# A change to a kernel

A Trainium2 kernel in raw Bass. Each change is traced through the code before it is run; then its result is given, and at the end why.

## The inputs

From the reference program:

~~~python
kernel_name = 'mk_flamingo_gated_d4_seqx_r8_2e169e'
~~~

The reference program's inputs, by name, type and shape:

~~~text
x: float32 [16, 56, 256]
ctx_2048: float32 [16, 1500, 256]
mask_BxSxS2_ff0: float32 [16, 56, 1500]
mask_1xSxS2_ff0: float32 [1, 56, 1500]
g_xattn: float32 [4]
g_ffn: float32 [4]
L0_ffn_w_gate_up: float32 [1408, 256]
L0_ffn_w_down: float32 [256, 704]
L1_xattn_Wq: float32 [256, 256]
L1_xattn_Wg: float32 [256, 256]
L1_xattn_bg: float32 [256]
L1_xattn_Wkv: float32 [512, 256]
L1_xattn_Wo: float32 [256, 256]
L1_ffn_ln1_w: float32 [256]
L1_ffn_ln2_w: float32 [256]
L1_ffn_Wq: float32 [256, 4096]
L1_ffn_Wk: float32 [256, 512]
L1_ffn_Wv: float32 [256, 512]
L1_ffn_Wo: float32 [4096, 256]
L1_ffn_Wr: float32 [256, 32]
L1_ffn_expert_bias: float32 [32]
L1_ffn_Wg: float32 [32, 256, 128]
L1_ffn_Wu: float32 [32, 256, 128]
L1_ffn_Wd: float32 [32, 128, 256]
L1_ffn_Wsg: float32 [256, 128]
L1_ffn_Wsu: float32 [256, 128]
L1_ffn_Wsd: float32 [128, 256]
L2_xattn_wq: float32 [256, 256]
L2_xattn_bq: float32 [256]
L2_xattn_wk: float32 [256, 256]
L2_xattn_bk: float32 [256]
L2_xattn_wv: float32 [256, 256]
L2_xattn_bv: float32 [256]
L2_xattn_wo: float32 [256, 256]
L2_xattn_bo: float32 [256]
L2_ffn_W_fc: float32 [1024, 256]
L2_ffn_W_proj: float32 [256, 1024]
L3_xattn_Wq: float32 [256, 2048]
L3_xattn_bq: float32 [2048]
L3_xattn_Wk: float32 [256, 512]
L3_xattn_bk: float32 [512]
L3_xattn_Wv: float32 [256, 512]
L3_xattn_bv: float32 [512]
L3_xattn_Wo: float32 [2048, 256]
L3_xattn_qn_w: float32 [128]
L3_xattn_kn_w: float32 [128]
L3_ffn_expert_bias: float32 [8]
L3_ffn_gate_w: float32 [8, 256]
L3_ffn_w1: float32 [8, 128, 256]
L3_ffn_w2: float32 [8, 256, 128]
L3_ffn_w3: float32 [8, 128, 256]
L3_ffn_sw1: float32 [128, 256]
L3_ffn_sw2: float32 [256, 128]
L3_ffn_sw3: float32 [128, 256]
~~~

## The kernel

This version passes the check below. Parts that the changes do not touch are left out, as marked.

~~~python
from contextlib import ExitStack
import numpy as np
import concourse.bass as bass
from concourse import mybir
F32 = mybir.dt.float32
BF16 = mybir.dt.bfloat16
F32R = mybir.dt.float32r
ALU = mybir.AluOpType
ACT = mybir.ActivationFunctionType
AX = mybir.AxisListType
B, SQ, D, SK = 16, 56, 256, 1500
PAIRS = B // 2
SLOT = 64
KC = 125
NKC = SK // KC
THIRD = SK // 3
HEADS = 16
ROUND = 12582912.0
C_IDENT, C_HEAD, C_OMASK, C_KVMASK, C_KEEP0, C_ADD0, C_ADD1, C_COS, C_SIN, C_PAIR, C_END = np.cumsum(
    [0, 128, 8, 128, 136, SQ, SQ, SQ, SLOT, SLOT, 2]).tolist()
def constants():
    p = np.arange(128)
    c = np.zeros((128, C_END), np.float32)
    c[:, C_IDENT:C_IDENT + 128] = np.eye(128)
    c[:, C_HEAD:C_HEAD + 8] = 0.25 * (p[:, None] // 16 == np.arange(8)[None, :])
    c[:, C_PAIR:C_PAIR + 2] = 0.25 * (p[:, None] // 16 % 2 == np.arange(2)[None, :])
    c[:, C_OMASK:C_OMASK + 128] = ((p[:, None] % 32 >= 16) == (np.arange(128)[None, :] >= 64))
    c[:, C_KVMASK:C_KVMASK + 128] = (p[:, None] // 16 == p[None, :] // 16)
    c[:, C_KVMASK + 128:C_KVMASK + 136] = (p[:, None] // 16 == np.arange(8)[None, :])
    keep = np.arange(SQ)[None, :] <= (p % SLOT)[:, None]
    c[:, C_KEEP0:C_KEEP0 + SQ] = keep
    c[:, C_ADD0:C_ADD0 + SQ] = np.where(keep, 0.0, -10000.0)
    c[:, C_ADD1:C_ADD1 + SQ] = np.where(keep, 0.0, -1e9)
    inv = 1.0 / np.float32(10000.0) ** (np.arange(0, 128, 2, dtype=np.float32) / np.float32(128))
# ... lines 35 to 41 stand in the diff
        self.n = 0
    def __call__(self):
        self.n += 1
        return self.n
class Stage:
    def __init__(self, nc, ctx, name, sems, kept="", side=None):
        self.nc, self.ctx, self.name, self.side = nc, ctx, name, side
        self.sem = {}
# ... lines 50 to 53 left out
    def sb(self, name, shape, dt=F32):
        return self.ctx.enter_context(self.nc.sbuf_tensor(f"{self.name}_{name}", shape, dt, side=self.side))
# ... lines 56 to 60 left out
        for n, after in zip(nums, nums[1:] + [None]):
# ... lines 62 to 66 left out
class Ahead:
    def __init__(self, nc, ctx, name, weights, side=None):
        self.ctx = ctx
        self.st = Stage(nc, ctx, name, "weights_in", side=side)
# ... lines 71 to 73 left out
    def begin(self, sy):
        if not self.begun:
            for k, source in self.sources.items():
                dst = self.tensors[k]
                sy.dma_start(dst[:, :, :] if len(dst.shape) == 3 else dst[:, :], source).then_inc(self.st.sem["weights_in"], 16)
        self.begun = True
    def begin_part(self, sy, i):
        if i < len(self.sources):
            k = list(self.sources)[i]
            dst = self.tensors[k]
            sy.dma_start(dst[:, :, :] if len(dst.shape) == 3 else dst[:, :], self.sources[k]).then_inc(self.st.sem["weights_in"], 16)
# ... lines 85 to 115 left out
def again(row, times):
    return row.unsqueeze(1).to_broadcast([row.shape[0], times, row.shape[1]])
# ... lines 118 to 121 left out
    def __init__(self, st, i=""):
# ... lines 123 to 126 left out
def layernorm_start(v, s, step, ln, x_tile):
# ... lines 128 to 133 left out
    v.tensor_scalar(ln.var[:, :], ln.mv[:, 1:2], 1e-5, None, ALU.add).then_inc(s["var_ready"], 1)
# ... lines 135 to 144 left out
def transpose_pair(pe, out_bank, src, ident):
    pe.transpose(out_bank[:, 0:128], src[:, 0:128], ident)
    return pe.transpose(out_bank[:, 128:256], src[:, 128:256], ident)
def quantise_vector(v, s, step, src, scratch, q, scale, inv):
    v.tensor_reduce(scale, src, AX.X, ALU.max, apply_absolute_value=True).then_inc(s["v"], 1)
# ... lines 150 to 154 left out
    v.tensor_scalar(scratch, src, inv, ROUND, ALU.mult, ALU.add).then_inc(s["v"], 1)
# ... lines 156 to 176 left out
    def get(self, eng, key):
        j, n = self.where(key)
        eng.wait_ge(self.filled_sems[j], n + 1)
        return self.tiles[j], self.copied_sems[j]
# ... lines 181 to 183 left out
    def copied(self, eng, key):
        j, n = self.where(key)
        eng.wait_ge(self.copied_sems[j], n + 1)
def bank_sems(name, count):
    return " ".join(f"filled_{name}{j} copied_{name}{j}" for j in range(count))
def heads_plan(kind):
# ... lines 190 to 197 left out
    for g in range(groups + 2):
# ... lines 199 to 212 left out
        if kind == 0:
# ... lines 214 to 217 left out
            plan += soft("T", 0) + scores(2, 1) + front(3, "QB") + top + soft("T", 1) + soft("T", 2) + second + done + soft("T", 3)
            plan += back(1, "Y")
        else:
# ... lines 221 to 224 left out
            plan += weigh(2) + back(2, "Y3") + front(3, "Q2") + scores(1, 1) + front(2, "L") + soft("T", 0) + scores(2, 0) + front(3, "QT")
            if now and g % 2 and g // 2 + 1 < B:
                plan += [("K", (g // 2 + 1, 0))]
            plan += soft("T", 1) + front(3, "QH") + scores(2, 1) + soft("T", 2) + front(3, "QB") + top + [("K", (g // 2, 1))] * even
            plan += done + soft("T", 3) + [("V", (g // 2, 3, 6))] * even + back(1, "Y")
# ... lines 230 to 232 left out
def head_attention(nc, core, kind, w, gate):
    RING = 32
    with ExitStack() as ctx:
        st = Stage(nc, ctx, f"xh{kind}",
                   "load padded scales_done stored v w_ready w_high here high_done low_done q_high q_low keys_high "
                   "var_ready rstd_ready xn_ready q_ready q_rows neg_max exp_done weighed oT_ready divided added "
# ... lines 239 to 241 left out
        sb, tb, ob = Banks(st, "s", 4), Banks(st, "t", 3), Banks(st, "o", 1)
# ... lines 243 to 253 left out
        queries_high, queries_low = ([st.sb(f"{n}{i}", [128, 2, 2, 2, SLOT], F32R) for i in range(2)]
# ... lines 255 to 271 left out
        for op, at in plan:
# ... lines 273 to 284 left out
            if op == "T":
# ... lines 286 to 291 left out
        with ExitStack() as setup:
# ... lines 293 to 297 left out
            with nc.Block() as block:
                @block.sync
                def _(sy):
                    n = 0
                    def load(dst, src):
                        nonlocal n
                        n += 1
                        sy.dma_start(dst, src).then_inc(s["load"], 16)
                    if kind == 2:
# ... lines 307 to 309 left out
                        sy.sem_inc(s["w_ready"], 1)
# ... lines 311 to 316 left out
                    if kind == 2:
                        sy.wait_ge(s["scales_done"], 1)
                        sy.dma_start(w["scales"].rearrange("(k p) -> p k", p=128), w_scale[:, :],
                                     allow_slow_non_contiguous=True).then_inc(s["stored"], 16)
                        sy.wait_ge(s["stored"], 16)
                        sy.dma_start(sq_all[:, :], every_row(w["scales"][0:D])).then_inc(s["stored"], 16)
                        sy.dma_start(so_all[:, :], every_row(w["scales"][D:2 * D])).then_inc(s["stored"], 16)
                        sy.wait_ge(s["stored"], 48)
                @block.vector
                def _(v):
# ... lines 327 to 331 left out
                    else:
# ... lines 333 to 335 left out
                        for i, (src, k) in enumerate(((wq_row, 0), (wq_row, 1), (wo_row, 0), (wo_row, 1))):
                            if i:
                                v.wait_ge(s["filled_s0"], i)
                            quantise_vector(v, s, step, src[:, k, :], src[:, k, :], w_int[:, :],
                                            w_scale[:, i:i + 1], inv[:, 0:1])
                            v.wait_ge(s["q_ready"], i + 1)
                        v.sem_inc(s["scales_done"], 1)
# ... lines 343 to 365 left out
        with nc.Block() as block:
            @block.sync
            def _(sy):
                def context_here(b):
                    if b < B:
                        sy.wait_ge(s["ctx_in"], 16 * (b + 1))
                        sy.sem_inc(s["here"], 1)
                def rest(b):
                    if kind == 0:
                        sy.dma_start(values[b % 2][:, :, :], w["ctx"][b]).then_inc(s[f"values_in{b % 2}"], 16)
                    if kind == 2:
                        for r in (0, SLOT):
# ... lines 378 to 394 left out
            def _(pe):
# ... lines 396 to 449 left out
                def turn(m):
                    pe.wait_ge(s["exp_done"], m + 1)
# ... lines 452 to 510 left out
            def _(v):
                step = Tally()
                def masked(g, j, pair):
                    b = g // 2
                    for r in (2 * pair, 2 * pair + 1):
# ... lines 516 to 519 left out
                        if kind == 0:
                            add = mask[0][:, (j // 2) * THIRD:(j // 2 + 1) * THIRD]
                        else:
                            add = mask[b % 2][:, j * THIRD:(j + 1) * THIRD]
# ... lines 524 to 527 left out
                        v.tensor_tensor_reduce(soft[m % 8][:, j * THIRD:(j + 1) * THIRD], bank[:, 0:THIRD], add, 1.0, -3.0e38,
                                               ALU.add, ALU.max, tops[g % 2][:, r, j:j + 1]).then_inc(copied, 1)
# ... lines 530 to 534 left out
                def take_out(g):
# ... lines 536 to 546 left out
                    v.tensor_tensor(outT[:, half, b % 2 * SLOT:b % 2 * SLOT + SQ], o_cut[:, 0, :], o_cut[:, 1, :],
                                    ALU.add).then_inc(s["oT_ready"], 1)
                def scaled_product(key, all_scales, bias, sem):
# ... lines 550 to 553 left out
                    v.tensor_tensor(row[:, :], row[:, :], bias[:, :], ALU.add).then_inc(sem, 1)
                def divide(u):
                    v.wait_ge(s["exp_done"], 16 * u + 16)
# ... lines 557 to 571 left out
                def add_to(u):
                    tile = core.x[:, u, :]
                    v.scalar_tensor_tensor(out=tile, in0=row[:, :], scalar=core.gates[:, gate:gate + 1], in1=tile, op0=ALU.mult,
                                           op1=ALU.add).then_inc(s["added"], 1)
                for op, m in plan:
# ... lines 577 to 619 left out
                    elif op == "Y":
# ... lines 621 to 623 left out
                        else:
                            v.tensor_tensor(row[:, :], row[:, :], bv_all[:, :], ALU.add).then_inc(s["v"], 1)
# ... lines 626 to 632 left out
            def _(a):
                def copy_pair(key, dst, bf=False):
                    bank, copied = sb.get(a, key)
                    src = bank[:, 0:128].bitcast(BF16) if bf else bank[:, 0:D]
                    a.activation(dst[:, :, :].rearrange("p k n -> p (k n)"), src, ACT.Copy).then_inc(copied, 1)
                for op, m in plan:
# ... lines 639 to 669 left out
                    elif op == "E":
# ... lines 671 to 673 left out
                        a.activation(soft[m % 8][:, :], soft[m % 8][:, :], ACT.Exp, bias=neg_max[:, m % RING:m % RING + 1],
                                     accum_out=sums[:, m % RING:m % RING + 1]).then_inc(s["exp_done"], 1)
# ... lines 676 to 702 left out
def grouped_queries(nc, core, w, early, kept, queries_dram, parts, raw, ctx_high, ctx_low, mask):
    with ExitStack() as ctx:
        st = Stage(nc, ctx, "xq", "v made var_ready rstd_ready xn_ready w_high w_low squared summed norm_ready scaled "
                                  "q_high q_low stored0 stored1 ctx_in high_done low_done padded mask_in " + bank_sems("s", 4) + " " + bank_sems("t", 3), side="right")
        s = st.sem
        sb, tb = Banks(st, "s", 4), Banks(st, "t", 3)
# ... lines 709 to 726 left out
        with nc.Block() as block:
            @block.sync
            def _(sy):
                early.begin(sy)
                def third(j):
                    sy.dma_start(raw[:, :, :], w["ctxT"][0][:, :, j * THIRD:(j + 1) * THIRD]).then_inc(s["ctx_in"], 16)
# ... lines 733 to 741 left out
                for u in range(PAIRS):
                    sy.wait_ge(s["q_low"], 4 * u + 4)
                    if u >= 2:
                        sy.wait_ge(s[f"stored{u % 2}"], 64 * (u // 2))
                    for i, part in enumerate((high, low)):
                        for b in range(2):
                            sy.dma_start(queries_dram[i, 2 * u + b].rearrange("p (h q) -> p h q", h=HEADS),
                                         whole(part[u % 2][:, :, b * SLOT:(b + 1) * SLOT])).then_inc(s[f"stored{u % 2}"], 16)
                for i in range(2):
                    sy.wait_ge(s[f"stored{i}"], 32 * PAIRS)
# ... lines 752 to 777 left out
            def _(v):
# ... lines 779 to 782 left out
                for op, u in plan:
# ... lines 784 to 792 left out
                    elif op == "product":
# ... lines 794 to 797 left out
                        for i in range(4):
                            bank, copied = sb.get(v, ("q", u, i))
                            v.tensor_tensor(rows[u % 2][:, 4 * i:4 * i + 4, :].rearrange("p h d -> p (h d)"), bank[:, :],
                                            bq_all[:, i * 512:(i + 1) * 512], ALU.add).then_inc(copied, 1)
                        for i in range(4):
                            v.wait_ge(s["squared"], 4 * u + i + 1)
                            v.tensor_reduce(square_sum[u % 2][:, 4 * i:4 * i + 4], squares[i][:, :].rearrange("p (h d) -> p h d", h=4),
                                            AX.X, ALU.add).then_inc(s["summed"], 1)
                    elif op == "turn":
                        for i in range(4):
# ... lines 808 to 815 left out
                            v.sem_inc(sb_low, 1)
            @block.scalar
            def _(a):
                for j in range(3):
                    a.wait_ge(s["ctx_in"], 16 * (j + 1))
                    a.activation(ctx_high[:, :, j * THIRD:(j + 1) * THIRD], raw[:, :, :], ACT.Copy).then_inc(s["high_done"], 1)
# ... lines 822 to 824 left out
                for op, u in plan:
# ... lines 826 to 839 left out
                    elif op == "turn":
                        if u == 0:
                            a.wait_ge(s["made"], 1)
                        if u >= 2:
                            a.wait_ge(s[f"stored{u % 2}"], 64 * (u // 2))
# ... lines 845 to 849 left out
            def _(g):
                for j in range(3):
                    cols = slice(j * THIRD, (j + 1) * THIRD)
                    g.wait_ge(s["high_done"], j + 1)
                    g.tensor_tensor(ctx_low[:, :, cols], raw[:, :, :], whole(ctx_high[:, :, cols]), ALU.subtract).then_inc(s["low_done"], 1)
# ... lines 855 to 876 left out
def grouped_plan():
# ... lines 878 to 880 left out
    for m in range(8 * B):
        b, i = m // 8, m % 8
        to, last = (b + i // 4, 1 - i // 4), (b, i // 4)
# ... lines 884 to 893 left out
def grouped_attention(nc, core, w, gate, early, kept):
    RING = 32
    queries_dram = nc.dram_tensor("x3_queries", (2, B, 128, HEADS * SLOT), F32, kind="Internal").ap()
    with ExitStack() as ctx:
        weights = Stage(nc, ctx, "xgw", "unused")
        parts = {name: [weights.sb(f"{name}_{part}", [128, 2, 512], F32R) for part in ("high", "low")] for name in ("wk", "wv")}
        raw = weights.sb("raw", [128, 2, THIRD])
# ... lines 901 to 905 left out
        st = Stage(nc, ctx, "xg",
                   "made q_in0 q_in1 ctx_in high_done low_done squared summed norm_ready scaled keys_high "
                   "neg_max exp_done recip p_ready weighed "
                   + bank_sems("s", 4) + " " + bank_sems("t", 3) + " " + bank_sems("o", 1))
        s = st.sem
        sb, tb, ob = Banks(st, "s", 4), Banks(st, "t", 3), Banks(st, "o", 1)
# ... lines 912 to 927 left out
        for op, at in plan:
# ... lines 929 to 944 left out
        with nc.Block() as block:
# ... lines 946 to 1172 left out
            def _(g):
                for op, at in plan:
# ... lines 1175 to 1179 left out
                    elif op == "KS":
# ... lines 1181 to 1183 left out
                        g.tensor_scalar(total, total, 1.0 / 128, 1e-6, ALU.mult, ALU.add).then_inc(s["norm_ready"], 1)
# ... lines 1185 to 1191 left out
                    elif op == "N":
                        m, r = at, at % RING
                        g.wait_ge(s["exp_done"], m + 1)
                        g.tensor_tensor(recip[:, r:r + 1], sums[:, r:r + 1], core.minus_one[:, 0:1], ALU.pow).then_inc(s["recip"], 1)
                        g.wait_ge(s["recip"], m + 1)
                        g.tensor_tensor(soft[m % 3][:, :], soft[m % 3][:, :], recip[:, r:r + 1].to_broadcast([128, SK]),
                                        ALU.mult).then_inc(s["p_ready"], 1)
        st.reset()
    kept.end()
def round_to_integers(v, s, step, work, q, limit, sem):
    v.tensor_scalar(work, work, ROUND, None, ALU.add).then_inc(s["v"], 1)
# ... lines 1203 to 1206 left out
def quantise_many(v, s, step, src, q, scale, inv, sem):
    v.tensor_reduce(scale, src, AX.X, ALU.max, apply_absolute_value=True).then_inc(s["v"], 1)
# ... lines 1209 to 1213 left out
    v.tensor_tensor(src, src, spread(inv, src.shape[2]), ALU.mult).then_inc(s["v"], 1)
    v.wait_ge(s["v"], step())
    round_to_integers(v, s, step, src, q, 127.0, sem)
def chunks_of(n, size=128):
    return [(at, min(size, n - at)) for at in range(0, n, size)]
def ffn_int8(nc, core, w, gate):
# ... lines 1220 to 1223 left out
    with ExitStack() as ctx:
        st = Stage(nc, ctx, "f0", "load stored v up_ints down_ints q_ready var_ready rstd_ready xn_ready "
                                  "silu_done hidden most_copied added " + bank_sems("s", 4) + " " + bank_sems("t", 2) + " " + bank_sems("y", 1))
        s = st.sem
        sb, tb, yb = Banks(st, "s", 4), Banks(st, "t", 2), Banks(st, "y", 1)
# ... lines 1229 to 1242 left out
        with nc.Block() as block:
            @block.sync
            def _(sy):
# ... lines 1246 to 1248 left out
                sy.dma_start(w["scales"].rearrange("(k p) -> p k", p=128), w_scale[:, :],
                             allow_slow_non_contiguous=True).then_inc(s["stored"], 16)
                sy.wait_ge(s["stored"], 16)
                sy.dma_start(up_all[:, :], w["scales"][0:WIDE].unsqueeze(0).to_broadcast([128, WIDE])).then_inc(s["stored"], 16)
                sy.dma_start(down_all[:, :], w["scales"][WIDE:WIDE + D].unsqueeze(0).to_broadcast([128, D])).then_inc(s["stored"], 16)
                sy.wait_ge(s["stored"], 48)
# ... lines 1255 to 1302 left out
        with nc.Fori(0, PAIRS // TILES) as t:
            with nc.Block() as block:
# ... lines 1305 to 1334 left out
                def _(v):
# ... lines 1336 to 1342 left out
                    for op, u in plan:
# ... lines 1344 to 1366 left out
                        elif op == "out":
# ... lines 1368 to 1374 left out
                            v.scalar_tensor_tensor(out=tile, in0=y[:, :], scalar=core.gates[:, gate:gate + 1], in1=tile,
                                                   op0=ALU.mult, op1=ALU.add).then_inc(s["added"], 1)
# ... lines 1377 to 1415 left out
        u, at = m // tile, m % tile
# ... lines 1417 to 1424 left out
def linear_attention(nc, core, w, gate, ahead):
    HV = D + 1
    PAIR = NKC // 2
    with ExitStack() as ctx:
        st = Stage(nc, ctx, "x1", "load keys_load ones weights_high low_weights high_done low_done var_ready rstd_ready xn_ready exp_q exp_g "
                                  "q_feature g_ready v exp_k cut_k kv_done taken kv_cut gated ctx_in0 ctx_in1 rows_in0 rows_in1 "
                   + bank_sems("s", 3) + " " + bank_sems("o", 4) + " " + bank_sems("t", 1))
        s = st.sem
        sb, ob, tb = Banks(st, "s", 3), Banks(st, "o", 4), Banks(st, "t", 1)
# ... lines 1434 to 1466 left out
        with nc.Block() as block:
            @block.sync
            def _(sy):
# ... lines 1470 to 1476 left out
                for dst, src in ((wqT, w["WqT"]), (wgT, w["WgT"]), (woT, w["WoT"])):
                    sy.dma_start(dst[:, :, :], src.rearrange("(k p) n -> p k n", p=128)).then_inc(s["load"], 16)
# ... lines 1479 to 1573 left out
            def _(v):
# ... lines 1575 to 1579 left out
                def features(u):
# ... lines 1581 to 1583 left out
                    v.tensor_tensor(g_row[:, :], bank[:, 0:D], bg_all[:, :], ALU.add).then_inc(copied, 1)
# ... lines 1585 to 1587 left out
                    v.scalar_tensor_tensor(out=q_feature[:, :, :], in0=q_raw[:, :, :], scalar=0.0, in1=q_exp[:, :, :],
                                           op0=ALU.max, op1=ALU.add).then_inc(s["q_feature"], 1)
                    v.wait_ge(s["exp_g"], u + 1)
                    v.tensor_scalar(g_exp[:, :], g_exp[:, :], 1.0, None, ALU.add).then_inc(s["v"], 1)
                    v.wait_ge(s["v"], step())
                    v.reciprocal(g_exp[:, :], g_exp[:, :]).then_inc(s["g_ready"], 1)
                def feature(m):
# ... lines 1595 to 1598 left out
                    v.scalar_tensor_tensor(out=k_feature[m % 4][:, :], in0=bank[0:KC, :], scalar=0.0,
                                           in1=k_exp[m % 4][:, :], op0=ALU.max, op1=ALU.add).then_inc(copied, 1)
                def cut(b):
# ... lines 1602 to 1605 left out
                    v.tensor_tensor(kv[:, :, 128:136], summary[:, :, D:HV].to_broadcast([128, 2, 8]),
                                    again(c[:, C_KVMASK + 128:C_KVMASK + 136], 2), ALU.mult).then_inc(s["kv_cut"], 1)
# ... lines 1608 to 1610 left out
                    v.sem_inc(s["kv_cut"], 1)
                def divide(b):
# ... lines 1613 to 1617 left out
                    v.tensor_scalar(den[r, :, :], view[:, :, 128:136], 1e-6, None, ALU.add).then_inc(s["v"], 1)
# ... lines 1619 to 1629 left out
                for op, m in plan:
# ... lines 1631 to 1636 left out
                    elif op == "H":
                        b, cols = m // 3, slice(m % 3 * 4 * KC, (m % 3 + 1) * 4 * KC)
# ... lines 1639 to 1650 left out
                    elif op == "Y":
                        bank, copied = tb.get(v, ("Y", m))
                        tile = core.x[:, m, :]
                        v.scalar_tensor_tensor(out=tile, in0=bank[:, 0:D], scalar=core.gates[:, gate:gate + 1], in1=tile,
                                               op0=ALU.mult, op1=ALU.add).then_inc(copied, 1)
            @block.scalar
            def _(a):
                a.wait_ge(s["keys_load"], 16)
                a.activation(wk_high[:, :, :], wkvT[:, :, 0:D], ACT.Copy).then_inc(s["weights_high"], 1)
                for op, m in plan:
                    if op == "H":
                        b, cols = m // 3, slice(m % 3 * 4 * KC, (m % 3 + 1) * 4 * KC)
# ... lines 1663 to 1688 left out
                    elif op == "C":
# ... lines 1690 to 1696 left out
                        for h in range(2):
                            ob.copied(a, ("kv", m, h))
                            a.sem_inc(s["taken"], 1)
# ... lines 1700 to 1718 left out
def ffn_ternary(nc, core, w, gate, ahead):
    HID, GROUP, TILES = 1024, 64, 4
    with ExitStack() as ctx:
        st = Stage(nc, ctx, "f2", "load v ints var_ready rstd_ready xn_ready hidden summed ms_ready "
                                  "h_rstd " + bank_sems("s", 4) + " " + bank_sems("t", 2) + " " + bank_sems("y", 2))
        s = st.sem
        sb, tb, yb = Banks(st, "s", 4), Banks(st, "t", 2), Banks(st, "y", 2)
# ... lines 1726 to 1738 left out
        with nc.Block() as block:
# ... lines 1740 to 1749 left out
            def _(v):
                step = Tally()
                v.wait_ge(s["load"], 32)
                for k in ("fc", "proj"):
# ... lines 1754 to 1756 left out
                    v.tensor_reduce(mean[:, :], h, AX.X, ALU.add, apply_absolute_value=True).then_inc(s["v"], 1)
# ... lines 1758 to 1766 left out
                    v.tensor_scalar(f, h, ROUND, None, ALU.add).then_inc(s["v"], 1)
# ... lines 1768 to 1816 left out
        with nc.Fori(0, PAIRS // TILES) as t:
            with nc.Block() as block:
# ... lines 1819 to 1849 left out
                def _(v):
                    step = Tally()
                    for op, u in plan:
# ... lines 1853 to 1859 left out
                        elif op == "up":
# ... lines 1861 to 1864 left out
                            for i in range(2):
                                sb.copied(v, ("h", u, i))
                                part = slice(i * 512, (i + 1) * 512)
                                v.tensor_tensor(hidden[u % 2][:, part], relu[u % 2][:, part], relu[u % 2][:, part],
                                                ALU.mult).then_inc(s["hidden"], 1)
                        elif op == "turn":
                            v.wait_ge(s["summed"], u + 1)
                            v.tensor_scalar(ms[:, u:u + 1], ms[:, u:u + 1], 1.0 / HID, float(np.finfo(np.float32).eps), ALU.mult,
                                            ALU.add).then_inc(s["ms_ready"], 1)
                        elif op == "out":
# ... lines 1875 to 1879 left out
                            v.scalar_tensor_tensor(out=tile, in0=bank[:, 0:D], scalar=gated[:, u:u + 1], in1=tile,
                                                   op0=ALU.mult, op1=ALU.add).then_inc(copied, 1)
# ... lines 1882 to 1919 left out
class Router:
# ... lines 1921 to 1929 left out
    def vector(self, v, s, step):
        n = self.experts
        v.tensor_scalar(self.score[:, :], self.score[:, :], 1.0, None, ALU.add).then_inc(s["v"], 1)
# ... lines 1933 to 1935 left out
        v.tensor_tensor(self.biased[:, 0:n], self.score[:, :], self.bias[:, :], ALU.add).then_inc(s["v"], 1)
# ... lines 1937 to 1949 left out
        if not self.normalise:
            v.tensor_tensor(self.weights[:, :], self.sel[:, :], self.score[:, :], ALU.mult).then_inc(s["routed"], 1)
# ... lines 1952 to 1954 left out
        v.tensor_reduce(self.total[:, :], self.sel[:, :], AX.X, ALU.add).then_inc(s["v"], 1)
# ... lines 1956 to 1958 left out
        v.tensor_scalar(self.weights[:, :], self.sel[:, :], self.total[:, 0:1], None, ALU.mult).then_inc(s["routed"], 1)
def store_weights(sy, s, t, router, dram, before=0):
    sy.dma_start(dram.rearrange("e (t b q) -> e t b q", b=2, q=SQ)[:, bass.ds(t, 1), :, :].rearrange("e a b q -> e (a b) q"),
                 router.weightsT[:, :].rearrange("e (b q) -> e b q", b=2)[:, :, 0:SQ]).then_inc(s["stored"], 16)
    sy.wait_ge(s["stored"], 16 * (before + 1))
AHEAD = ((1, 1, 0, 1, 0), (1, 1, 0, 0, 0))
def front_plan(tiles):
    def norm(u):
        return [(op, u, 0) for op in ("P", "P2", "P3", "P4")]
    plan = norm(0) + [("PT", 0, 0), ("V", 0, 0)] + [("R", 0, i) for i in range(2)]
    for op in norm(1):
        plan += [op, ("R", 0, len([key for key in plan if key[0] == "R"]))]
    plan += [("R", 0, i) for i in range(6, 9)] + [("PT", 1, 0)]
    for u in range(tiles):
        ahead = [("V", u + 1, 0)] + [("R", u + 1, i) for i in range(9)] if u + 1 < tiles else []
# ... lines 1974 to 1983 left out
        for n in range(8):
            some = 2 if len(ahead) > 8 - n else 1
            plan += [("T", u, n)] + ahead[:some] + [("O", u, n - 1)] * (n > 0)
            ahead = ahead[some:]
            plan += late.get(n, []) + early.get(n - 1, [])
        plan += [("O", u, 7)]
    u = tiles - 1
    return plan + [("A", u, i) for i in range(4)] + [(op, u, 0) for op in ("H0", "H2", "H3", "H1", "H4", "H5")]
def transformer_front(nc, core, w, residual, tokT, ahead):
    NH, KV, HD, TILES = 32, 4, 128, 8
# ... lines 1994 to 2000 stand in the diff
        c = core.consts
        ident = c[:, C_IDENT:C_IDENT + 128]
        cos, sin = c[:, C_COS:C_COS + SLOT], c[:, C_SIN:C_SIN + SLOT]
        ln = LayernormBuffers(st)
        normed = [st.sb(f"normed{i}", [128, D]) for i in range(3)]
        wq, wo, wk, wv, wr, bias_all = (ahead.tensors[k] for k in ("wq", "wo", "wk", "wv", "wr", "bias_all"))
        router = Router(st, 32, 8, bias_all, True)
        junk = st.sb("junk", [128, D])
        ms, rstd = st.sb("ms", [128, 1]), st.sb("h_rstd", [128, 1])
        h_row = st.sb("h_row", [128, D])
# ... lines 2011 to 2019 stand in the diff
        soft = [st.sb(f"soft{i}", [128, 8, SQ]) for i in range(2)]
        tops, sums = st.sb("tops", [128, 8]), st.sb("sums", [128, 8])
        probs = [st.sb(f"probs{b}", [128, 16, 2, SLOT]) for b in range(2)]
        probsT = [st.sb(f"probsT{i}", [128, 512]) for i in range(2)]
        outT = st.sb("outT", [128, NH, 2, SLOT])
        with nc.Block() as block:
            @block.sync
# ... lines 2027 to 2036 left out
        for op, u, n in plan:
# ... lines 2038 to 2043 left out
            if op == "R":
                sb.number(("rope", u, n))
            if op == "S":
                sb.number(("s", u, n))
            if op == "T":
# ... lines 2049 to 2057 left out
        with nc.Fori(0, PAIRS // TILES) as t:
            with nc.Block() as block:
# ... lines 2060 to 2065 left out
                def _(pe):
# ... lines 2067 to 2073 left out
                    for op, u, n in plan:
# ... lines 2075 to 2082 left out
                        elif op == "R":
                            bank, filled = sb.take(pe, ("rope", u, n))
# ... lines 2085 to 2090 left out
                        elif op == "S":
                            b = n // 2
                            if n == 0:
                                pe.wait_ge(s["rope"], GROUPS * (u + 1))
# ... lines 2095 to 2101 left out
                        elif op == "T":
                            if n % 2 == 0:
                                pe.wait_ge(s["p_ready"], 4 * u + n // 2 + 1)
# ... lines 2105 to 2132 left out
                        elif op == "H5":
                            pe.wait_ge(s["routed"], u + 1)
# ... lines 2135 to 2137 left out
                def _(v):
                    step = Tally()
                    def mean_square(key):
                        v.wait_ge(s["squared"], norms[key] + 1)
                        v.tensor_scalar(ms[:, :], ms[:, :], 1.0 / D, 1e-5, ALU.mult, ALU.add).then_inc(s["ms_ready"], 1)
                    def scaled_row(src, key):
                        i = norms[key]
                        v.wait_ge(s["h_rstd"], i + 1)
                        if i:
                            before = [k for k in norms if norms[k] == i - 1][0]
                            tb.filled(v, ("hT", before[0][0], before[1]))
# ... lines 2149 to 2170 stand in the diff
                            v.wait_ge(s["p_ready"], 4 * u + n - 1)
                        bank, copied = sb.get(v, ("s", u, n))
                        v.scalar_tensor_tensor(out=work[:, :, :], in0=bank[:, 0:8 * SQ].rearrange("p (j q) -> p j q", j=8),
                                               scalar=float(np.float32(1.0 / np.sqrt(np.float32(HD)))),
                                               in1=again(c[:, C_ADD1:C_ADD1 + SQ], 8), op0=ALU.mult,
                                               op1=ALU.add).then_inc(copied, 1)
                        sb.copied(v, ("s", u, n))
                        if 4 * u + n:
                            v.wait_ge(s["masked"], 4 * u + n)
                        v.tensor_reduce(tops[:, :], work[:, :, :], AX.X, ALU.max).then_inc(s["v"], 1)
                        v.wait_ge(s["v"], step())
                        v.tensor_tensor(work[:, :, :], work[:, :, :], spread(tops[:, :], SQ), ALU.subtract).then_inc(s["masked"], 1)
                    def normalise(u, n):
                        work = soft[n % 2]
                        v.wait_ge(s["exp_done"], 4 * u + n + 1)
                        if 4 * u + n:
                            v.wait_ge(s["p_ready"], 4 * u + n)
                        v.tensor_reduce(sums[:, :], work[:, :, :], AX.X, ALU.add).then_inc(s["v"], 1)
# ... lines 2189 to 2195 left out
                        v.tensor_tensor(probs[b][:, at:at + 8, b, 0:SQ], work[:, :, :], spread(sums[:, :], SQ),
                                        ALU.mult).then_inc(s["p_ready"], 1)
                    for op, u, n in plan:
# ... lines 2199 to 2212 left out
                        elif op == "R":
# ... lines 2214 to 2218 left out
                        elif op == "H0":
                            bank, copied = ab.get(v, ("att", u))
                            v.wait_ge(s["normed"], u + 1)
                            v.tensor_tensor(x2[:, :], bank[:, 0:D], normed[u % 3][:, :], ALU.add).then_inc(copied, 1)
                            ab.copied(v, ("att", u))
                            v.tensor_copy(tile_of(residual, t * TILES + u), x2[:, :]).then_inc(s["x2_ready"], 1)
                        elif op == "H1":
                            v.wait_ge(s["half_done"], norms["H0", u] + 1)
                            tb.copied(v, ("hT", "H", u))
                            for k in range(2):
                                v.tensor_copy(tokT[:, k, bass.ds(t * TILES + u, 1), :, :].rearrange("p a b q -> p (a b) q"),
                                              out_T[:, k, :].rearrange("p (b q) -> p b q", b=2)[:, :, 0:SQ]).then_inc(s["tok_ready"], 1)
# ... lines 2231 to 2236 left out
                def _(a):
                    def columns(op, u, weight, dst):
                        bank, copied = tb.get(a, ("hT", op[0], u))
                        a.activation(dst[:, 0, :], bank[:, 0:128], ACT.Copy, scale=weight[:, 0:1]).then_inc(s["half_done"], 1)
                        a.activation(dst[:, 1, :], bank[:, 128:256], ACT.Copy, scale=weight[:, 1:2]).then_inc(copied, 1)
                    for op, u, n in plan:
# ... lines 2243 to 2246 left out
                            a.activation(junk[:, :], ln.xn[:, :], ACT.Square, accum_out=ms[:, 0:1]).then_inc(s["squared"], 1)
                        elif op == "PT":
                            if u >= 2:
                                sb.filled(a, ("rope", u - 2, GROUPS - 1))
                            columns(op, u, core.column("f1_ln1"), in_T[u % 2])
                        elif op == "V":
                            bank, copied = sb.get(a, ("v", u))
                            if u >= 2:
# ... lines 2255 to 2266 stand in the diff
                        elif op == "T":
                            bank, copied = tb.get(a, ("pT", u, n))
                            if (u, n) >= (0, 2):
                                tb.filled(a, ("o", u, n - 2) if n >= 2 else ("o", u - 1, n + 6))
                            a.activation(probsT[n % 2][:, :], bank[:, :], ACT.Copy).then_inc(copied, 1)
                        elif op == "O":
                            bank, copied = tb.get(a, ("o", u, n))
# ... lines 2274 to 2282 left out
                        elif op == "H1":
                            if u:
                                tb.filled(a, ("logit", u - 1))
                                a.wait_ge(s["tok_ready"], 2 * u)
                            columns(op, u, core.column("f1_ln2"), out_T)
                        elif op == "H4":
                            bank, copied = tb.get(a, ("logit", u))
                            if u:
                                a.wait_ge(s["routed"], u)
                            a.activation(router.score[:, :], bank[:, 0:32], ACT.Exp, scale=-1.0).then_inc(copied, 1)
                        elif op == "H5":
                            bank, copied = tb.get(a, ("wT", u))
                            if u:
                                a.wait_ge(s["stored"], 16 * u)
                            a.activation(router.weightsT[:, :], bank[0:32, 0:128], ACT.Copy).then_inc(copied, 1)
                @block.gpsimd
                def _(g):
                    for op, u, n in plan:
                        if op == "P":
                            layernorm_pool(g, s, ln, core.minus_half, u)
                            g.wait_ge(s["rstd_ready"], u + 1)
                        elif op in ("P3", "H2"):
                            i = norms["P" if op == "P3" else "H0", u]
                            g.wait_ge(s["ms_ready"], i + 1)
                            if i:
# ... lines 2308 to 2322 stand in the diff
    with ExitStack() as ctx:
        st = Stage(nc, ctx, "f3a", "load v var_ready rstd_ready xn_ready tok_ready routed stored " + bank_sems("t", 4))
        s = st.sem
        tb = Banks(st, "t", 4)
        ident = core.consts[:, C_IDENT:C_IDENT + 128]
        lns = [LayernormBuffers(st, i) for i in range(2)]
        wr, bias_all = st.sb("wr", [128, 2, 8]), st.sb("bias_all", [128, 8])
        router = Router(st, 8, 2, bias_all, False)
# ... lines 2331 to 2341 left out
        with nc.Fori(0, PAIRS // TILES) as t:
            with nc.Block() as block:
# ... lines 2344 to 2349 left out
                def _(pe):
                    for op, u in plan:
# ... lines 2352 to 2361 left out
                        elif op == "route":
                            pe.wait_ge(s["routed"], u + 1)
# ... lines 2364 to 2366 left out
                def _(v):
                    step = Tally()
                    for op, u in plan:
# ... lines 2370 to 2376 left out
                        elif op == "scores":
                            tb.copied(v, ("rows", u))
                            for k in range(2):
                                v.tensor_copy(tokT[:, k, bass.ds(t * TILES + u, 1), :, :].rearrange("p a b q -> p (a b) q"),
                                              ln.xnT[:, k, :].rearrange("p (b q) -> p b q", b=2)[:, :, 0:SQ]).then_inc(s["tok_ready"], 1)
# ... lines 2382 to 2386 left out
                def _(a):
                    for op, u in plan:
# ... lines 2389 to 2391 left out
                        if op == "rows":
                            if u >= 2:
                                tb.filled(a, ("scores", u - 2))
                                a.wait_ge(s["tok_ready"], 2 * u - 2)
                            a.activation(lns[u % 2].xnT[:, :, :].rearrange("p k n -> p (k n)"), bank[:, 0:D], ACT.Copy).then_inc(copied, 1)
                        elif op == "scores":
                            if u:
                                a.wait_ge(s["routed"], u)
                            a.activation(router.score[:, :], bank[:, 0:8], ACT.Exp, scale=-1.0).then_inc(copied, 1)
                        elif op == "route":
                            if u:
                                a.wait_ge(s["stored"], 16 * u)
# ... lines 2404 to 2411 left out
def experts(nc, core, name, gate, tokT, residual, wgu_dram, wd_dram, weights_dram, count, scale_gate, per):
    HALF = TOKENS // 2
    SHARED = per
    with ExitStack() as ctx:
        st = Stage(nc, ctx, name, "load padded silu_done act_ready down_done summed drained " + bank_sems("s", 4),
                   kept=" ".join(f"weights_in{i}" for i in range(per)))
        s = st.sem
        sb = Banks(st, "s", 4)
# ... lines 2420 to 2427 left out
        yT = st.sb("yT", [128, 2, PAIRS, 2, SLOT])
# ... lines 2429 to 2438 left out
        def expert_block(slots, first, last, arrivals=None, following=None):
# ... lines 2440 to 2451 left out
            def get(eng, key):
                j, n = bank_of[key]
                eng.wait_ge(sb.filled_sems[j], n + 1)
                return sb.tiles[j], sb.copied_sems[j]
            def copied(eng, key):
                j, n = bank_of[key]
                eng.wait_ge(sb.copied_sems[j], n + 1)
            with nc.Block() as block:
# ... lines 2460 to 2490 left out
                def _(v):
                    for n, (i, h) in enumerate(jobs):
                        part = slice(h * HALF, (h + 1) * HALF)
# ... lines 2494 to 2506 left out
                def _(a):
                    for n, (i, h) in enumerate(jobs):
# ... lines 2509 to 2513 left out
                        else:
# ... lines 2515 to 2519 left out
                            a.sem_inc(s["silu_done"], 1)
# ... lines 2521 to 2547 left out
        with nc.Block() as block:
# ... lines 2549 to 2575 left out
            def _(v):
                for i in range(PAIRS):
                    bank, done = sb.get(v, ("y", i))
                    v.scalar_tensor_tensor(out=core.x[:, i, :], in0=bank[:, 0:D], scalar=core.gates[:, gate:gate + 1],
                                           in1=core.x[:, i, :], op0=ALU.mult, op1=ALU.add).then_inc(done, 1)
# ... lines 2581 to 2604 left out
        at = 0
        for key, (_, n) in COLUMNS.items():
# ... lines 2607 to 2611 left out
        def sb(name, shape, dt=F32):
            return ctx.enter_context(nc.sbuf_tensor(name, shape, dt))
        core = Core(sb)
# ... lines 2615 to 2667 left out
def _laid_out(inputs):
    a = {k: np.ascontiguousarray(v) for k, v in inputs.items()}
    x = np.zeros((PAIRS, 2, SLOT, D), np.float32)
# ... lines 2671 to 2673 left out
    a["ctx"] = np.ascontiguousarray(ctx.reshape(B, NKC, KC, D).transpose(0, 2, 1, 3))
    a["ctxT"] = np.ascontiguousarray(ctx.transpose(0, 2, 1).reshape(B, 2, 128, SK).transpose(0, 2, 1, 3))
    a["gates"] = np.ascontiguousarray(np.broadcast_to(np.concatenate([a.pop("g_xattn"), a.pop("g_ffn")])[None], (128, 8)))
# ... lines 2677 to 2708 left out
~~~

## The check

Each version is built for the chip and then run in the instruction-level simulator with its race detector on. The run must end, and the outputs must be finite and agree with the reference within bounds. A version can fail by a data race, a semaphore race, a deadlock, NaN or inf, wrong values, a read of memory that it has not written, or a refusal by the build. The simulator fills memory that was never written with NaN and refuses most reads of bytes that still belong to an earlier tile.

## Change 1, to the kernel above

~~~diff
--- before.py
+++ after.py
@@ -35,7 +35,7 @@
     ang = np.zeros((SLOT, 64), np.float32)
     ang[:SQ] = np.arange(SQ, dtype=np.float32)[:, None] * inv[None, :]
     c[:, C_COS:C_COS + SLOT] = np.concatenate([np.cos(ang), np.cos(ang)], 1).T
-    c[:, C_SIN:C_SIN + SLOT] = np.concatenate([np.sin(ang), -np.sin(ang)], 1).T
+    c[:, C_SIN:C_SIN + SLOT] = np.concatenate([-np.sin(ang), np.sin(ang)], 1).T
     return c
 class Tally:
     def __init__(self):
@@ -1994,7 +1994,7 @@
     GROUPS = 1 + NH // 4
     with ExitStack() as ctx:
         st = Stage(nc, ctx, "f1a", "made v normed var_ready rstd_ready xn_ready squared ms_ready h_rstd h_ready half_done "
-                                   "cos_done turned_v turned_p rope masked exp_done p_ready routed x2_ready tok_ready stored "
+                                   "cos_done swapped turned rope masked exp_done p_ready routed x2_ready tok_ready stored "
                    + bank_sems("s", 4) + " " + bank_sems("t", 3) + " " + bank_sems("a", 1))
         s = st.sem
         sb, tb, ab = Banks(st, "s", 4), Banks(st, "t", 3), Banks(st, "a", 1)
@@ -2011,9 +2011,9 @@
         in_T = [st.sb(f"in_T{i}", [128, 2, 128]) for i in range(2)]
         out_T = st.sb("out_T", [128, 2, 128])
         x2 = st.sb("x2", [128, D])
-        raw = [st.sb(f"raw{i}", [128, 4, 2, SLOT]) for i in range(2)]
+        swapped = [st.sb(f"swapped{i}", [128, 4, 2, SLOT]) for i in range(2)]
         by_cos = st.sb("by_cos", [128, 4, 2, SLOT])
-        by_sin = [st.sb(f"by_sin{i}", [128, 4, 2, SLOT]) for i in range(2)]
+        by_sin = st.sb("by_sin", [128, 4, 2, SLOT])
         keysT = [st.sb(f"keysT{i}", [128, KV, 2, SLOT]) for i in range(2)]
         queriesT = [st.sb(f"queriesT{i}", [128, 2, NH, SLOT]) for i in range(2)]
         values = [st.sb(f"values{i}", [128, KV * HD]) for i in range(2)]
@@ -2149,22 +2149,23 @@
                         v.tensor_scalar(h_row[:, :], src[:, :], rstd[:, 0:1], None, ALU.mult).then_inc(s["h_ready"], 1)
                     def turn(u, i):
                         r = GROUPS * u + i
-                        sb.copied(v, ("rope", u, i))
-                        src, turned = raw[i % 2 ^ u % 2], by_sin[i % 2 ^ u % 2]
+                        bank, copied = sb.get(v, ("rope", u, i))
+                        src = swapped[r % 2]
                         if r:
                             v.wait_ge(s["rope"], r)
                         if i == 0 and u >= 2:
                             sb.filled(v, ("s", u - 2, 3))
-                        v.tensor_tensor(by_cos[:, :, :, :].rearrange("p h b q -> p (h b) q"), src[:, :, :, :].rearrange(
-                            "p h b q -> p (h b) q"), again(cos, 8), ALU.mult).then_inc(s["cos_done"], 1)
-                        v.tensor_tensor(turned[0:64, :, :, :].rearrange("p h b q -> p (h b) q"), src[64:128, :, :, :].rearrange(
-                            "p h b q -> p (h b) q"), again(sin[64:128, :], 8), ALU.mult).then_inc(s["turned_v"], 1)
+                        v.tensor_tensor(by_cos[:, :, :, :].rearrange("p h b q -> p (h b) q"), bank[:, :].rearrange(
+                            "p (a q) -> p a q", a=8), again(cos, 8), ALU.mult).then_inc(s["cos_done"], 1)
+                        v.wait_ge(s["swapped"], 2 * r + 2)
+                        v.tensor_tensor(by_sin[:, :, :, :].rearrange("p h b q -> p (h b) q"), src[:, :, :, :].rearrange(
+                            "p h b q -> p (h b) q"), again(sin, 8), ALU.mult).then_inc(s["turned"], 1)
                         v.wait_ge(s["cos_done"], r + 1)
-                        v.wait_ge(s["turned_v"], r + 1)
-                        v.wait_ge(s["turned_p"], r + 1)
+                        v.sem_inc(copied, 1)
+                        v.wait_ge(s["turned"], r + 1)
                         dst = keysT[u % 2][:, :, :, :] if i == 0 else \
                             queriesT[u % 2][:, :, 4 * (i - 1):4 * i, :].rearrange("p b h q -> p h b q")
-                        v.tensor_tensor(dst, by_cos[:, :, :, :], turned[:, :, :, :], ALU.add).then_inc(s["rope"], 1)
+                        v.tensor_tensor(dst, by_cos[:, :, :, :], by_sin[:, :, :, :], ALU.add).then_inc(s["rope"], 1)
                     def mask_scores(u, n):
                         work = soft[n % 2]
                         if 4 * u + n >= 2:
@@ -2255,12 +2256,13 @@
                                 tb.filled(a, ("o", u - 2, 7))
                             a.activation(values[u % 2][:, :], bank[:, :], ACT.Copy).then_inc(copied, 1)
                         elif op == "R":
-                            bank, copied = sb.get(a, ("rope", u, n))
+                            bank, _ = sb.get(a, ("rope", u, n))
                             r = GROUPS * u + n
                             if r >= 2:
-                                a.wait_ge(s["rope"], r - 1)
-                            a.activation(raw[n % 2 ^ u % 2][:, :, :, :].rearrange("p h b q -> p (h b q)"), bank[:, :],
-                                         ACT.Copy).then_inc(copied, 1)
+                                a.wait_ge(s["turned"], r - 1)
+                            for to, at in ((slice(0, 64), slice(64, 128)), (slice(64, 128), slice(0, 64))):
+                                a.activation(swapped[r % 2][to, :, :, :].rearrange("p h b q -> p (h b q)"), bank[at, :],
+                                             ACT.Copy).then_inc(s["swapped"], 1)
                         elif op == "S":
                             a.wait_ge(s["masked"], 4 * u + n + 1)
                             a.activation(soft[n % 2][:, :, :], soft[n % 2][:, :, :], ACT.Exp).then_inc(s["exp_done"], 1)
@@ -2308,15 +2310,6 @@
                                 g.wait_ge(s["h_ready"], i)
                             g.tensor_tensor(rstd[:, :], ms[:, :], core.minus_half[:, 0:1], ALU.pow).then_inc(s["h_rstd"], 1)
                             g.wait_ge(s["h_rstd"], i + 1)
-                        elif op == "R":
-                            r, j = GROUPS * u + n, n % 2 ^ u % 2
-                            sb.copied(g, ("rope", u, n))
-                            if r >= 2:
-                                g.wait_ge(s["rope"], r - 1)
-                            g.tensor_tensor(by_sin[j][64:128, :, :, :].rearrange("p h b q -> p (h b) q"),
-                                            raw[j][0:64, :, :, :].rearrange("p h b q -> p (h b) q"),
-                                            again(sin[0:64, :], 8), ALU.mult).then_inc(s["turned_p"], 1)
-                            g.wait_ge(s["turned_p"], r + 1)
             st.reset()
 def router_front(nc, core, w, tokT):
     TILES = 4
~~~

### Trace

1. The diff, hunk by hunk.
 - `constants()`: the sign halves of the `C_SIN` table change places.
 - Stage "f1a": `turned_v turned_p` become `swapped turned`.
 - Buffers: `raw` (two) becomes `swapped` (two); `by_sin` goes from two tensors to one; each is [128, 4, 2, 64] F32.
 - Vector `turn(u, i)`: reads the rope bank directly for `by_cos`, reads `swapped[r % 2]` for `by_sin`, and increments the bank's `copied` itself.
 - Scalar "R": two 64-partition copies from the bank into `swapped[r % 2]`, each adding one to `swapped`; it no longer increments `copied`.
 - GpSimd "R": removed.

2. Are the values the same? Before, `turned[0:64]` was raw[64:128] times `sin[64:128]`, which held -sin, and `turned[64:128]` was raw[0:64] times +sin. Now rows 0 to 63 of `swapped` hold bank rows 64 to 127, and rows 64 to 127 hold bank rows 0 to 63. The new table has -sin in its first half and +sin in its second. Both halves give the old products, and `by_cos` is still the source times `cos`. The arithmetic is unchanged.

3. Shapes and operands. The bank holds 512 fp32 columns, and `"p (a q) -> p a q", a=8` gives [128, 8, 64]. `again(cos, 8)` and `again(sin, 8)` give [128, 8, 64], as do the outputs merged over (h b). Each Scalar copy has 64 partitions and 512 columns on both sides, starting at 0 or 64. `by_cos` takes one PSUM input and one SBUF input, and the Trainium skill's PSUM page limits a Vector instruction to one PSUM tensor input. The `by_sin` product has both SBUF inputs at partition 0, as does the final add. All are fp32, so no narrow write into PSUM arises. These operands are legal.

4. Space. The old set took 4 + 2 + 4 = 10 KiB per partition; the new one takes 4 + 2 + 2 = 8 KiB. It shrinks.

5. Is `swapped` overwritten early? Scalar at r waits `turned >= r-1`, when r >= 2. For r = 2 that is 1, so the product of r = 0, which read slot 0, has finished. For r = 10 (u = 1, i = 1) it is 9, so r = 8 has finished with slot 0. For the last, r = 71, it is 70, so r = 69 has finished with slot 1. Vector's `v.wait_ge(s["swapped"], 2 * r + 2)` asks for 2, 22 and 144, and two increments per group give exactly those after both halves. Both halves are written before the read.

6. Are `by_cos` and `by_sin` safe with one slot each? At r, `v.wait_ge(s["rope"], r)` means that the add of r-1 has completed before either is rewritten. The add itself follows waits on `cos_done >= r+1` and `turned >= r+1`, which cover the same-engine read after write that the Vector page says needs a semaphore. Both close on those waits.

7. Can PE refill the bank while it is still being read? Vector issues `v.sem_inc(copied, 1)` after `v.wait_ge(s["swapped"], 2 * r + 2)` and `v.wait_ge(s["cos_done"], r + 1)`. The first covers both Scalar reads, the second the Vector read. The increment is a sequencer instruction, but both completions have been waited for before it. There is one `copied` increment per fill, as before, since Scalar now discards its handle with `bank, _`.

8. Deadlock? PE's refill now waits for Vector rather than Scalar. Vector needs `filled`, then Scalar's two copies of the same group, then its own products. Scalar needs only `filled` and the turn of r-2. These printed edges point to the same or an earlier group, for example r = 4 to r = 2. Vector's dispatch lines around "R" are left out, but the printed dependencies show no cycle. `turned_p` had its waits in `turn` and in the removed GpSimd block, and all are gone together. No printed line still uses `raw` of this stage or indexes `by_sin` as a list.

9. What orders the two readers of the bank? Scalar does `bank, _ = sb.get(a, ("rope", u, n))`, which waits for `filled_sems[j] >= n+1`. Vector does `bank, copied = sb.get(v, ("rope", u, i))`, with the same wait. Vector then waits only for `rope >= r` before issuing `by_cos`; its `swapped` wait comes after that instruction. Scalar waits only for `turned >= r-1`.

10. Run r = 0: PE's increment of `filled` releases both. Scalar reads `bank[64:128, :]`, then `bank[0:64, :]`; Vector reads all 128 partitions of that same bank in one instruction. Neither waits for the other. At r = 10 Vector needs `rope >= 10` and Scalar needs `turned >= 9`, both facts about earlier groups, so again nothing separates the two reads. At r = 71 the same holds with 71 and 70.

11. Does read against read matter? The Trainium skill's PSUM page says that ScalarE and VectorE must not access one bank and quadrant at the same time, and reports ScalarE-read with VectorE-read raising `PSUM_COLLISION`, with wrong data read. Splitting Scalar's copy does not help: the Vector instruction covers all four quadrants, so either half overlaps it. The old code avoided this with `sb.copied(v, ("rope", u, i))` before Vector touched anything, and then read `raw` in SBUF. That wait was removed with the change. Whether a given schedule overlaps the two depends on Vector being free soon after the fill. At r = 0 the last common gate is the fill itself, although unseen earlier Vector work may delay one side.

12. Do other accesses add a fault? The final `rope` add still writes `keysT` or `queriesT` behind the same `sb.filled(v, ("s", u - 2, 3))` guard at i = 0. `swapped` as a semaphore has Scalar as its only incrementer and `turned` has Vector. No semaphore race appears.

13. Weighing. Values, shapes, space, counts, slot reuse and release of the bank all close. One fault remains: Scalar's half-bank reads and Vector's `by_cos` read of the same PSUM bank are unordered in every group. Two plain reads do not conflict as memory contents, so a check that ignores bank collisions would let this pass. By the chip's rule it is a PSUM bank conflict. The forecast is a data race of that kind, held with moderate confidence.

Verdict before the run: it fails with a data race (chance of passing: 42 in 100).

### Result

The version failed with a data race.

~~~text
PsumBankConflict: PSUM bank conflict (core 0): Activation READ(f1a_s1) and the earlier DVE READ(f1a_s1) both use PSUM bank 1, partitions 64-95, and nothing orders them: the earlier instruction is DVE instruction #1721 and engine Activation is only synchronized with DVE instructions through #1720.
Prior Instruction I-16059 : DVE TensorTensor wait:S[f1a_filled_s1]>=1 out=[dt.float32@f1a_by_cos_set:[[512, 128], [1, 512]]] in=[dt.float32@f1a_s1_set:[[512, 128], [1, 512]], dt.float32@tables_set+568:[[698, 128], [0, 8], [1, 64]]] op=AluOpType.mult  update:S[f1a_cos_done]++1
Current Instruction I-17651 : ACT Activation wait:S[f1a_filled_s1]>=1 out=[dt.float32@f1a_swapped0_set:[[512, 64], [1, 512]]] in=[dt.float32@f1a_s1_set+32768:[[512, 64], [1, 512]], 0, 1, 0] func=ActivationFunctionType.Copy  update:S[f1a_swapped]++1
~~~

## Trying a fix

Step 10 found this fault. In the message, DVE's earlier instruction #1721 is `by_cos` reading `f1a_s1`; Activation's read of partitions 64-95 in bank 1 waits only for `f1a_filled_s1` >= 1. The repair must make `by_cos` wait for both Scalar reads.

~~~diff
--- before.py
+++ after.py
@@ -2156,7 +2156,7 @@
                         if i == 0 and u >= 2:
                             sb.filled(v, ("s", u - 2, 3))
+                        v.wait_ge(s["swapped"], 2 * r + 2)
                         v.tensor_tensor(by_cos[:, :, :, :].rearrange("p h b q -> p (h b) q"), bank[:, :].rearrange(
                             "p (a q) -> p a q", a=8), again(cos, 8), ALU.mult).then_inc(s["cos_done"], 1)
-                        v.wait_ge(s["swapped"], 2 * r + 2)
                         v.tensor_tensor(by_sin[:, :, :, :].rearrange("p h b q -> p (h b) q"), src[:, :, :, :].rearrange(
                             "p h b q -> p (h b) q"), again(sin, 8), ALU.mult).then_inc(s["turned"], 1)
~~~

The moved wait places `by_cos` after both Scalar reads, and `copied` still follows the Vector read, so each bank is read by one engine at a time. Counts and space stay the same. Scalar's copies at r need only the fill and the product of r-2, so no cycle arises; the old code also waited there for Scalar's copy. What remains is a fault in a left-out line that this conflict hid, which seems unlikely. Chance of passing: 92 in 100.

The patched version passed the check.

The run confirms that the moved wait closes the conflict and that no hidden fault or deadlock follows in the simulator; the patched version was not run on a chip. The patch cures the fault: Scalar's two reads really finish before `by_cos` starts. The overlap that it takes away, `by_cos` beside those copies, was the fault itself. The rest of the change stays. The try's "must" is too strong, since an order in the other direction would also separate the reads; making Scalar wait for `cos_done` instead is untried.

## Why change 1 failed

The deciding rule is the one in the printed message: two engines use one PSUM bank and quadrant, reads included, and nothing orders them. The Trainium skill's PSUM page gives the harm on a chip: a ScalarE read and a VectorE read of one bank and quadrant, overlapping in time, raise `PSUM_COLLISION` and mostly return wrong data. Before the change, `sb.copied(v, ("rope", u, i))` held Vector back, and its products read `raw` in SBUF. A chip would be harmed whenever the two reads overlap in time (not run).

The trace in hindsight. The forecast was right. Steps 10 and 11 decided it.

Step 9 is false in "waits only for `rope >= r`": at i = 0 with u >= 2, Vector also waits through `sb.filled(v, ("s", u - 2, 3))`, and at r = 0 it has no `rope` wait. The step's "Scalar waits only for `turned >= r-1`" is likewise false at r = 0 and r = 1, where Scalar has no `turned` wait. None of this orders Vector's read against Scalar's copies of the same group.

Recounted and right: the thresholds 2, 22 and 144, the last r of 71, and 10 KiB against 8 KiB. The doubt in step 13, whether the check counts bank collisions between reads, is settled: it does. Step 8 rested partly on left-out dispatch lines; the patched version, which only moves one wait earlier, ran to its end.

To carry over. When a change gives a PSUM bank a second reader on another engine, look for a wait between the two reads themselves: a shared wait on the fill orders neither, and ScalarE and VectorE reads of one bank and quadrant collide when they overlap in time.
